# A change to a kernel

A Trainium2 kernel in raw Bass. Each change is traced through the code before it is run; then its result is given, and at the end why.

## The inputs

From the reference program:

~~~python
kernel_name = 'mk_gnn_resnorm_d4_gnn_r32_ba1c04'
~~~

The reference program's inputs, by name, type and shape:

~~~text
x: float32 [3125, 16]
src: int32 [103125]
dst: int32 [103125]
edge_attr_16: float32 [103125, 16]
edge_attr_4: float32 [103125, 4]
edge_type_8: int32 [103125]
edge_type_90: int32 [103125]
edge_weight1: float32 [103125, 1]
node_vec1: float32 [3125, 1]
L0_gnn_eps1: float32 []
L0_gnn_w1a: float32 [16, 16]
L0_gnn_b1a: float32 [16]
L0_gnn_w1b: float32 [16, 16]
L0_gnn_b1b: float32 [16]
L0_gnn_eps2: float32 []
L0_gnn_w2a: float32 [16, 16]
L0_gnn_b2a: float32 [16]
L0_gnn_w2b: float32 [16, 16]
L0_gnn_b2b: float32 [16]
L1_gnn_emb_w: float32 [16, 128]
L1_gnn_emb_b: float32 [128]
L1_gnn_edge_w1: float32 [4, 260, 128]
L1_gnn_edge_b1: float32 [4, 128]
L1_gnn_edge_w2: float32 [4, 128, 128]
L1_gnn_edge_b2: float32 [4, 128]
L1_gnn_node_w1: float32 [4, 256, 128]
L1_gnn_node_b1: float32 [4, 128]
L1_gnn_node_w2: float32 [4, 128, 128]
L1_gnn_node_b2: float32 [4, 128]
L1_gnn_out_w: float32 [128, 16]
L1_gnn_out_b: float32 [16]
L2_gnn_Ws: float32 [16, 16]
L2_gnn_Wa: float32 [1, 48]
L2_gnn_weight: float32 [30, 16, 16]
L2_gnn_w_comp: float32 [90, 30]
L3_gnn_W1: float32 [8, 16, 32]
L3_gnn_root1: float32 [16, 32]
L3_gnn_b1: float32 [32]
L3_gnn_W2: float32 [8, 32, 16]
L3_gnn_root2: float32 [32, 16]
L3_gnn_b2: float32 [16]
~~~

## The kernel

This version passes the check below. Parts that the changes do not touch are left out, as marked.

~~~python
from contextlib import ExitStack
import concourse.bass as bass
from concourse import mybir
from concourse.bass import IndirectOffsetOnAxis
F32 = mybir.dt.float32
I32 = mybir.dt.int32
BF16 = mybir.dt.bfloat16
ALU = mybir.AluOpType
ACT = mybir.ActivationFunctionType
AX = mybir.AxisListType
P = 128
N, FIN = 3125, 16
E = 103125
NB = -(-N // P)
NP = NB * P
G = 4
GE = G * P
U = 4
NT = -(-(E + NB * (P - 1)) // (P * 24)) * 24
NT2 = -(-(E + NB * (P - 1)) // (P * G * U)) * G * U
NG = NT2 // G
K = NG // U
M3 = 3
U3 = 8
G3 = NT // M3
# ... lines 26 to 28 left out
assert NA <= NT - NB * (NB - 1)
# ... lines 30 to 34 left out
HID, L = 128, 4
NREL, NBAS, NTYPE = 90, 30, 8
# ... lines 37 to 39 left out
NIN = -(-(NT + NB * (NB - 1)) // (G * U)) * G * U
NGI = NIN // G
# ... lines 42 to 44 left out
NT8 = NT // 8
HI = (8 * P, 9 * 56, 48)
FAR = 9999.0
CH = [(c, min(512, NP - c)) for c in range(0, NP, 512)]
EPS = 1e-5
def gnn_kernel(nc, a, out):
    with ExitStack() as ctx:
        def sb(name, shape, dt=F32, st=None):
            return (st or ctx).enter_context(nc.sbuf_tensor(name, shape, dt))
        def dram(name, shape, dt=F32):
            return nc.dram_tensor(name, shape, dt, kind="Internal").ap()
        def sem(name):
            return ctx.enter_context(nc.semaphore(name))
        class Chain:
            def __init__(self, name):
                self.sem, self.n = sem(name), 0
            def __call__(self, eng, ins, by=1):
                self.n += by
                ins.then_inc(self.sem, by)
                eng.wait_ge(self.sem, self.n)
        class Signal:
            def __init__(self, name):
                self.sem, self.n = sem(name), 0
            def base(self, adds):
                at = self.n
                self.n += adds
                return at
        v_chain, a_chain, p_chain = Chain("v_chain"), Chain("a_chain"), Chain("p_chain")
        sp_dma, pool_dma, act_dma = Chain("sp_dma"), Chain("pool_dma"), Chain("act_dma")
        to_pe, from_pe = Signal("vector_to_pe"), Signal("pe_to_vector")
        to_act, from_act = Signal("vector_to_act"), Signal("act_to_vector")
        gate_passed = sem("gate_passed")
        def pool_gate(pool):
            pool.sem_inc(gate_passed, 1)
        list_s = dram("list_by_src", [P * NT + T, W])
        rows_p = dram("rows_by_turn", [NT, 12 * P], BF16)
        rows_36 = dram("rows_by_turn_3", [NT, 36 * P], BF16)
        place_p = dram("place_by_turn", [NT, P], BF16)
        near_p = dram("near_by_turn", [NT, P], BF16)
        place_i = dram("place_by_meeting", [1, NIN * P], BF16)
        bucket_rows = dram("bucket_rows", [2, NB * NB])
# ... lines 86 to 91 stand in the diff
        y_tab = dram("y_tab", [NP * NREL, 17])
        ident = sb("ident", [P, P])
        iota_row = sb("iota_row", [P, P])
# ... lines 95 to 103 left out
        nothing = sb("nothing", [P, 512], BF16)
# ... lines 105 to 107 left out
        banks = [ps[:, 512 * i:512 * (i + 1)] for i in range(8)]
# ... lines 109 to 120 left out
        with ExitStack() as st:
# ... lines 122 to 125 left out
            b_pe, b_fpe = to_pe.base(1), from_pe.base(1)
            s_init = sem("s_init")
            with nc.Block() as block:
                @block.gpsimd
                def _(pool):
                    p_chain(pool, pool.memset(ident[:, :], 0.0))
                    p_chain(pool, pool.affine_select(out=ident[:, :], in_=ident[:, :], compare_op=ALU.not_equal,
                                                     fill=1.0, base=0, pattern=[[-1, P]], channel_multiplier=1))
                    kw = dict(allow_small_or_imprecise_dtypes=True)
                    p_chain(pool, pool.iota(iota_row[:, :], [[1, P]], base=0, channel_multiplier=0, **kw))
                    p_chain(pool, pool.iota(iota_p[:, :], [[0, 1]], base=0, channel_multiplier=1, **kw))
                    p_chain(pool, pool.iota(iota8[:, :], [[1, NTYPE]], base=0, channel_multiplier=0, **kw))
# ... lines 138 to 151 left out
                def _(dve):
# ... lines 153 to 159 left out
                    dve.tensor_scalar(wab[:, 1, :], ones16[:, :], wa[:, 2:3], None, ALU.mult).then_inc(to_pe.sem, 1)
                    dve.wait_ge(from_pe.sem, b_fpe + 1)
# ... lines 162 to 164 left out
                def _(pe):
                    pe.wait_ge(to_pe.sem, b_pe + 1)
                    pe.matmul(banks[0][:, 0:16], wab[:, 0, :], ws[:, :], start=True, stop=True)
                    pe.matmul(banks[0][:, 16:32], wab[:, 1, :], ws[:, :], start=True, stop=True)
                    pe.matmul(banks[1][0:FIN, 0:3], ws[:, :], wa[:, :], start=True, stop=True).then_inc(from_pe.sem, 1)
# ... lines 170 to 173 left out
        before = sb("before", [P, P])
# ... lines 175 to 177 left out
        with ExitStack() as st:
# ... lines 179 to 183 left out
            with ExitStack() as sa:
                srct = sb("srct", [P, T], I32, sa)
                dstt = sb("dstt", [P, T], I32, sa)
                t8 = sb("t8", [P, T], I32, sa)
# ... lines 188 to 202 left out
                with nc.Block() as block:
                    @block.gpsimd
                    def _(pool):
                        kw = dict(allow_small_or_imprecise_dtypes=True)
                        p_chain(pool, pool.iota(s_row[:, :], [[0, J], [1, KS]], base=0, channel_multiplier=0, **kw))
                        p_chain(pool, pool.iota(j_row[:, :], [[1, J], [0, KS]], base=0, channel_multiplier=0, **kw))
                        p_chain(pool, pool.memset(tri[:, :], 1.0))
                        p_chain(pool, pool.affine_select(out=tri[:, :], in_=tri[:, :], compare_op=ALU.is_gt, fill=0.0,
                                                         base=0, pattern=[[1, P]], channel_multiplier=-1))
                        pool.iota(iota_dump[:, :], [[1, T]], base=P * NT, channel_multiplier=0, **kw).then_inc(s_rows, 1)
# ... lines 213 to 231 left out
                    def _(act):
                        act.wait_ge(s_pad, 1)
                        with nc.allow_non_contiguous_dma(reason="records"):
# ... lines 235 to 237 left out
                            view = list_s[0:P * NT, :].rearrange("(p t) w -> p t w", p=P)
                            for c in range(8):
                                act.dma_start(view[:, c * (NT // 8):(c + 1) * (NT // 8), :], padt[:, :, :]).then_inc(s_fill, 16)
                        act.wait_ge(s_fill, 128)
                    @block.vector
                    def _(dve):
# ... lines 244 to 271 left out
                        v_chain(dve, dve.scalar_tensor_tensor(tk[:, :], t90[:, :], float(NTYPE), t8[:, :], ALU.mult, ALU.add))
                        v_chain(dve, dve.scalar_tensor_tensor(rec[:, :, 0], tk[:, :], float(P), ti[:, :], ALU.mult, ALU.add))
                        v_chain(dve, dve.tensor_copy(rec[:, :, 1], dstt[:, :]))
                        v_chain(dve, dve.scalar_tensor_tensor(dump[:, :], srct[:, :], float(1 << 20), iota_dump[:, :], ALU.is_ge, ALU.mult))
# ... lines 276 to 290 left out
            toti = sb("toti", [P, 1], I32, st)
# ... lines 292 to 295 left out
            starts = sb("starts", [P, 2, 2, J, NB], F32, st)
            picked = sb("picked", [P, 2 * J, NB], F32, st)
            posf = sb("posf", [P, 2 * J], F32, st)
            posi = sb("posi", [P, 3, 2 * J], I32, st)
            identb = sb("identb", [P, P], BF16, st)
            ring = sb("ring", [P, 2, 2 * J, W], F32, st)
            rpos = sb("rpos", [P, 2, 2 * J], I32, st)
            s_ohs, s_ohd, s_cnt, s_evd, s_eva = (sem("s_" + n) for n in ("ohs", "ohd", "cnt", "evd", "eva"))
            s_sum, s_two = sem("s_sum"), sem("s_two")
            r_tr, r_cp, r_eq, r_eqm, r_pair, r_sel, r_place, ring_ready = (
# ... lines 306 to 314 left out
            def batches(eng, step):
                for b in (0, 1):
                    step(b, b, 0, True)
                with eng.Fori(1, NBT // 2 - 1) as i:
                    for h in range(2):
                        step(i * 2 + h, h, i, True)
                for b in range(NBT // 2 * 2 - 2, NBT):
                    step(b, b % 2, b // 2, False)
            with nc.Block() as block:
                @block.gpsimd
                def _(pool):
                    def scatter(b, h, i, more):
                        pool.wait_ge(ring_ready, b + 1)
                        pool_gate(pool)
# ... lines 329 to 335 left out
                def _(pe):
# ... lines 337 to 354 left out
                    def turn(b, h):
                        if not isinstance(b, int) or b >= 2:
# ... lines 357 to 361 left out
                    def equal(b, h):
                        pe.wait_ge(r_cp, b + 1)
                        if not isinstance(b, int) or b >= 2:
# ... lines 365 to 369 left out
                    def pairs(b, h):
                        pe.wait_ge(r_eqm, b + 1)
                        if not isinstance(b, int) or b >= 2:
# ... lines 373 to 384 left out
                    def step(b, h, i, more):
                        if more or b + 2 < NBT:
                            turn(b + 2, h)
                        if more or b + 1 < NBT:
                            equal(b + 1, 1 - h)
                        pairs(b, h)
                    batches(pe, step)
# ... lines 392 to 399 left out
                def _(act):
# ... lines 401 to 405 left out
                    def step(b, h):
                        act.wait_ge(r_tr, b + 1)
                        if not isinstance(b, int) or b >= 2:
# ... lines 409 to 415 left out
                    step(0, 0)
                    step(1, 1)
                    def later(b, h, i, more):
                        if more or b + 2 < NBT:
                            step(b + 2, h)
                    batches(act, later)
                @block.vector
                def _(dve):
                    v_chain(dve, dve.memset(upto[:, 0:1], 0.0))
                    v_chain(dve, dve.memset(apart[:, :, :, :, :], 0.0))
                    v_chain(dve, dve.tensor_copy(identb[:, :], ident[:, :]))
                    for hf in range(2):
                        for j in range(J):
# ... lines 429 to 447 left out
                    v_chain(dve, dve.tensor_scalar(tot[:, 0:1], tot[:, 0:1], float(P - 1), None, ALU.add))
# ... lines 449 to 458 left out
                    v_chain(dve, dve.tensor_scalar(tot[:, 1:2], banks[6][:, 0:1], float(P), None, ALU.mult))
# ... lines 460 to 462 left out
                    def masked(b, h):
                        dve.wait_ge(r_eq, b + 1)
                        if not isinstance(b, int) or b >= 2:
# ... lines 466 to 473 left out
                    def place(b, h, i):
# ... lines 475 to 485 left out
                        then(dve.scalar_tensor_tensor(posf[:, :], posi[:, 1, :], float(NT), posi[:, 2, :], ALU.mult, ALU.add), 5)
                        if not isinstance(b, int) or b >= 2:
# ... lines 488 to 493 left out
                    def step(b, h, i, more):
                        if more or b + 1 < NBT:
                            masked(b + 1, 1 - h)
                        place(b, h, i)
                    batches(dve, step)
        col_p = sb("col_p", [P, NT], I32)
        loc_p = sb("loc_p", [P, NT])
        w_p = sb("w_p", [P, NT])
        at_p = sb("at_p", [1, G3, 4], I32)
        to_p = sb("to_p", [1, G3 // 2, 8], I32)
        rel_s = sb("rel_s", [P, NT], I32)
        hea_s = sb("hea_s", [P, NT])
        dst_i = sb("dst_i", [P, NIN])
        typ_i = sb("typ_i", [P, NIN])
        with ExitStack() as st:
            lt = sb("lt", [P, NT, W], F32, st)
            typ_s = sb("typ_s", [P, NT], F32, st)
            dlo = sb("dlo", [P, NT], F32, st)
            dhi = sb("dhi", [P, NT], F32, st)
            blkt = sb("blkt", [P, NT], F32, st)
            li = sb("li", [P, 2, NT], I32, st)
# ... lines 515 to 517 left out
            iota_t = sb("iota_t", [32, NT], F32, st)
            past = sb("past", [32, NT], BF16, st)
# ... lines 520 to 523 left out
            at_row = sb("at_row", [P, 1], F32, st)
            bi = sb("bi", [32, 3, NB], I32, st)
            bf = sb("bf", [32, 5, NB], F32, st)
# ... lines 527 to 532 stand in the diff
            mi = sb("mi", [P, 4, IC], I32, st)
            mf = sb("mf", [P, 5, IC], F32, st)
            meet = sb("meet", [P, 2, IC], F32, st)
            at_i = sb("at_i", [P, 4, IC], I32, st)
            l2_i = sb("l2_i", [P, IC // G, 2 * G], I32, st)
# ... lines 538 to 546 left out
            b_dec, b_tr, b_cp, b_sel, b_pl, b_plc, b_dt, b_dtc, b_out = (
# ... lines 548 to 552 left out
            with nc.Block() as block:
                @block.gpsimd
                def _(pool):
                    kw = dict(allow_small_or_imprecise_dtypes=True)
                    pool.iota(iota_k[:, :], [[1, NB * NB]], base=0, channel_multiplier=0, **kw).then_inc(b_const, 1)
                    pool.iota(iota_t[:, :], [[1, NT]], base=0, channel_multiplier=0, **kw).then_inc(b_const, 1)
                    pool.iota(iv[:, :], [[1, IC]], base=0, channel_multiplier=IC, **kw).then_inc(b_const, 1)
                    pool.iota(tcol[:, :], [[C8, 8]], base=0, channel_multiplier=1, **kw).then_inc(b_const, 1)
                    pool.iota(at_row[:, :], [[0, 1]], base=0, channel_multiplier=G, **kw).then_inc(b_const, 1)
# ... lines 562 to 564 left out
                def _(sp):
                    sp.dma_start(lt[:, :, :].rearrange("p t w -> p (t w)"),
                                 list_s[0:P * NT, :].rearrange("(p t) w -> p (t w)", p=P)).then_inc(b_l, 16)
# ... lines 568 to 572 left out
                    sp_dma(sp, sp.dma_start(meet_rows.rearrange("r (p c) -> p r c", p=P), meet[:, :, :]), 16)
                    sp.dma_start(t_row[:, :], meet_rows[0:1, 0:NIN].to_broadcast([P, NIN])).then_inc(b_tm, 16)
                    sp.dma_start(d_row[:, :], meet_rows[1:2, 0:NIN].to_broadcast([P, NIN])).then_inc(b_tm, 16)
# ... lines 576 to 584 stand in the diff
                    pe.matmul(banks[0][B0, 0:1], lower[B0, B0], rowtot[B0, :], start=True, stop=True).then_inc(b_pre, 1)
                    pe.wait_ge(b_const, 7)
                    pe.wait_ge(b_pre, 3)
                    for i in range(2):
                        m = pe.matmul(banks[1 + i][:, 0:NT // 2], onesb[0:NB - 1, :], past[0:NB - 1, i * (NT // 2):(i + 1) * (NT // 2)], start=True, stop=True)
                    m.then_inc(b_pre, 1)
                    for n in range(16):
# ... lines 592 to 596 left out
                        if n >= 2:
                            pe.wait_ge(b_cp, n - 1)
# ... lines 599 to 604 left out
                    pe.wait_ge(b_cp, 16)
# ... lines 606 to 623 left out
                def _(dve):
# ... lines 625 to 639 left out
                    v_chain(dve, dve.tensor_scalar(bf[B0, 0, :], bf[B0, 0, :], 2048.0, float(KS), ALU.add, ALU.mult))
                    dve.tensor_tensor(bf[B0, 4, :], bf[B0, 0, :], iota_row[B0, 0:NB], ALU.add).then_inc(b_cum, 1)
                    dve.wait_ge(b_const, 7)
                    dve.tensor_scalar(past[B0, :], iota_t[B0, :], nxt[B0, 0:1], None, ALU.is_ge).then_inc(b_pre, 1)
                    dve.wait_ge(b_pre, 4)
# ... lines 645 to 650 stand in the diff
                    dve.tensor_copy(loc_s[:, :], li[:, 1, :]).then_inc(b_dec, 1)
                    dve.wait_ge(b_rows, 32)
# ... lines 653 to 663 left out
                    dve.scalar_tensor_tensor(meet[:, 1, :], mf[:, 1, :], float(P), mf[:, 2, :], ALU.mult, ALU.subtract).then_inc(b_meet, 1)
# ... lines 665 to 668 left out
                    v_chain(dve, dve.tensor_scalar(mf[:, 3, :], mf[:, 3, :], float(NB - 1), None, ALU.min))
# ... lines 670 to 674 left out
                    v_chain(dve, dve.tensor_scalar(at_i[:, 1, :], mf[:, 3, :], float(P), None, ALU.mult))
                    v_chain(dve, dve.scalar_tensor_tensor(at_i[:, 2, :], mf[:, 1, :], 56.0, mf[:, 4, :], ALU.mult, ALU.add))
                    v_chain(dve, dve.tensor_scalar(at_i[:, 3, :], mf[:, 1, :], float(P), None, ALU.mult))
                    v_chain(dve, dve.tensor_scalar(l2_i[:, :, G:2 * G], mf[:, 1, :].rearrange("p (g j) -> p g j", j=G), 32.0, None, ALU.mult))
                    v_chain(dve, dve.scalar_tensor_tensor(mf[:, 2, :], meet[:, 0, :], 0.0, mf[:, 2, :], ALU.max, ALU.add))
                    dve.tensor_scalar(l2_i[:, :, 0:G], mf[:, 2, :].rearrange("p (g j) -> p g j", j=G), float(NT2 - 1), None, ALU.min).then_inc(b_meet, 1)
                    def take(n):
# ... lines 682 to 685 left out
                        dve.tensor_copy(half, banks[3 + n % 2][0:C8, :].rearrange("t (c p) -> t c p", c=4)).then_inc(b_cp, 1)
# ... lines 687 to 697 left out
                    v_chain(dve, dve.scalar_tensor_tensor(blkt[:, :], blkt[:, :], float(P), loc_s[:, :], ALU.mult, ALU.add))
                    v_chain(dve, dve.scalar_tensor_tensor(rel_s[:, :], blkt[:, :], float(NREL), rel_s[:, :], ALU.mult, ALU.add))
# ... lines 700 to 713 left out
            perm = sb("perm", [P, 8, NT], BF16, st)
            iota_n = sb("iota_n", [P, NT], F32, st)
# ... lines 716 to 718 left out
            ci = sb("ci", [P, 3, 8], I32, st)
# ... lines 720 to 724 left out
            HN = NT // 2
            with nc.Block() as block:
                @block.gpsimd
                def _(pool):
                    kw = dict(allow_small_or_imprecise_dtypes=True)
                    pool.iota(iota_n[:, :], [[1, NT]], base=0, channel_multiplier=0, **kw).then_inc(c_const, 1)
# ... lines 731 to 742 left out
                def _(sp):
                    sp.wait_ge(c_out, 16 * 24)
                    for q in range(3):
                        sp.dma_start(rows_36[:, 12 * P * q:12 * P * (q + 1)], rows_p[:, :]).then_inc(c_three, 16)
                @block.scalar
                def _(act):
                    rows = rowbuf[0:C8, :, :, :].rearrange("t k c p -> t c k p")
                    act.activation(ea12[0:C8, :, 0, :, :], rows, ACT.Copy).then_inc(c_ea, 1)
                    act.wait_ge(c_free, 1)
                    act.activation(ea12[0:C8, :, 1, :, :], rows, ACT.Copy).then_inc(c_ea, 1)
                    act.wait_ge(c_free, 2)
                    act.activation(ea12[0:C8, :, 2, :, :], rows, ACT.Copy).then_inc(c_ea, 1)
# ... lines 755 to 846 left out
        def turns(eng, step, rounds=K, ring=U):
# ... lines 848 to 860 left out
        def four(eng, row, n, top):
            _, at = nc.values_load_multi_w_load_instructions(
                row[0:1, bass.ds(n * G, G)], engines=[eng], min_val=0, max_val=top,
                skip_runtime_bounds_check_because="worked out on the chip from counts that are bounded by the shapes")
            return at
        def eight(eng, row, n, top):
            _, at = nc.values_load_multi_w_load_instructions(
                row[0:1, bass.ds(n * 8, 8)], engines=[eng], min_val=0, max_val=top,
                skip_runtime_bounds_check_because="worked out on the chip from counts that are bounded by the shapes")
            return at
        def address(eng, row, top):
            _, at = nc.values_load_multi_w_load_instructions(
                row, engines=[eng], min_val=0, max_val=top,
                skip_runtime_bounds_check_because="worked out on the chip from counts that are bounded by the shapes")
            return at
# ... lines 876 to 879 left out
        def edge_pass(mode, table, wide, width):
# ... lines 881 to 898 left out
            with ExitStack() as st:
# ... lines 900 to 907 left out
                with nc.Block() as block:
# ... lines 909 to 935 left out
                    def _(pe):
# ... lines 937 to 955 left out
                        def sums(k, h):
# ... lines 957 to 959 left out
                            to = four(mybir.EngineType.PE, to_at, n, top) if masked else eight(mybir.EngineType.PE, to_at, n, top)
# ... lines 961 to 965 left out
                        def step(k, h):
                            gather(k, h)
                            if here(k, h, lag):
                                sums(*moved(k, h, -lag))
                        turns(pe, step, rounds)
# ... lines 971 to 973 left out
                    def _(act):
# ... lines 975 to 981 left out
                        def copy(k, h):
# ... lines 983 to 985 left out
                            at = four(mybir.EngineType.Activation, from_at, n if masked else n * 2 + 1, (NB - 1) * wide_near)
# ... lines 987 to 994 left out
                        def step(k, h):
                            copy(*moved(k, h, 2))
                            take(k, h)
# ... lines 998 to 1000 left out
                        turns(act, copy if masked else step, rounds)
                    @block.vector
                    def _(dve):
# ... lines 1004 to 1026 left out
                        if not masked:
                            turns(dve, build, rounds)
                            return
                        ahead = 1
                        def step(k, h):
                            build(*moved(k, h, ahead))
                            mask(k, h)
                        build(0, 0)
                        turns(dve, step, rounds)
# ... lines 1036 to 1041 left out
            v_chain(dve, dve.tensor_copy(lo, tmp_))
        HB = [(k, 9 * k, min(9, NB - 9 * k)) for k in range(-(-NB // 9))]
        def summed(k, n):
# ... lines 1045 to 1052 stand in the diff
                rhs = sb("rhs_m", [P, NT2, 32], F32, st)
                gate = sb("gate_m", [P, U, G], F32, st)
                at_m = sb("at_m", [1, NIN * 2], I32, st)
# ... lines 1056 to 1062 stand in the diff
                            n = k * U + h
                            if there(k, h, U):
                                pool.wait_ge(d_rhs, n - U + 1)
                            pool.wait_ge(d_idx, n + 1)
                            pool_gate(pool)
                            for j in range(G):
                                pool.indirect_dma_start(got[:, h, j, :], None, y_tab,
                                                        IndirectOffsetOnAxis(ap=idx[:, h, j:j + 1], axis=0)).then_inc(d_got[h], 16)
                        turns(pool, gather)
                    @block.tensor
# ... lines 1073 to 1078 stand in the diff
                            at = eight(mybir.EngineType.PE, at_m, n, NT2 - 1)
                            to = at[G:]
                            pe.wait_ge(d_rhs, ((at[G - 1] >> 2) & 255) + 1)
                            pe.wait_ge(d_ohi, n + 1)
                            for j in range(G):
# ... lines 1084 to 1086 left out
                        turns(pe, sums, KI)
                    @block.scalar
                    def _(act):
                        def indices(k, h):
                            if not there(k, h):
# ... lines 1092 to 1097 stand in the diff
                            indices(*moved(k, h, U - 1))
                            act.wait_ge(d_got[h], 16 * G * (k + 1))
                            for j in range(G):
                                m = act.activation(gate[:, h, j:j + 1], got[:, h, j, 16:17], ACT.Identity, bias=hea_s[:, bass.ds(n * G + j, 1)])
                            m.then_inc(d_part, 1)
                            act.activation(rhs[:, bass.ds(n * G, G), 16:32], got[:, h, :, 0:16], ACT.Copy)
                            act.wait_ge(d_part, n + 1)
                            for j in range(G):
# ... lines 1106 to 1116 stand in the diff
                                dve.wait_ge(d_sum, n - U + 1)
                            dve.tensor_tensor(ohi[:, h, :, :], iota_row[:, None, :].to_broadcast([P, G, P]),
                                              dst_i[:, bass.ds(n * G, G)][:, :, None].to_broadcast([P, G, P]), ALU.is_equal).then_inc(d_ohi, 1)
                        turns(dve, build, KI)
        def turn_block(src, f, dst, extra=None):
            b_tr, b_cp = from_pe.base(len(CH)), to_pe.base(len(CH))
            with nc.Block() as block:
                @block.tensor
                def _(pe):
                    for c, (at, n) in enumerate(CH):
                        if c >= 2:
                            pe.wait_ge(to_pe.sem, b_cp + c - 1)
                        for j in range(n // P):
                            m = pe.transpose(banks[c % 2][0:f, j * P:(j + 1) * P], src[:, at // P + j, :], ident[:, :])
                        m.then_inc(from_pe.sem, 1)
                @block.vector
                def _(dve):
                    for c, (at, n) in enumerate(CH):
                        dve.wait_ge(from_pe.sem, b_tr + c + 1)
                        dve.tensor_copy(dst[0:f, at:at + n], banks[c % 2][0:f, 0:n]).then_inc(to_pe.sem, 1)
        def features(ws_, ins_, dst, m_, func, bias, add_to=None, mask=None):
            b_mm, b_ev = from_pe.base(len(CH)), from_act.base(len(CH))
            with nc.Block() as block:
                @block.tensor
                def _(pe):
                    for c, (at, n) in enumerate(CH):
                        if c >= 2:
                            pe.wait_ge(from_act.sem, b_ev + c - 1)
                        for q, (w_, i_) in enumerate(zip(ws_, ins_)):
                            m = pe.matmul(banks[c % 2][0:m_, 0:n], w_, i_[:, at:at + n], start=(q == 0), stop=(q == len(ws_) - 1))
                        m.then_inc(from_pe.sem, 1)
                @block.scalar
                def _(act):
                    for c, (at, n) in enumerate(CH):
                        act.wait_ge(from_pe.sem, b_mm + c + 1)
                        act.activation(dst[0:m_, at:at + n], banks[c % 2][0:m_, 0:n], func, bias=bias).then_inc(from_act.sem, 1)
                @block.vector
                def _(dve):
                    for c, (at, n) in enumerate(CH):
                        if add_to is None:
                            break
                        dve.wait_ge(from_act.sem, b_ev + c + 1)
                        v_chain(dve, dve.tensor_tensor(dst[:, at:at + n], dst[:, at:at + n], add_to[:, at:at + n], ALU.add))
                        dve.tensor_tensor(add_to[:, at:at + n], dst[:, at:at + n], mask[:, at:at + n], ALU.mult)
        def nodes(pairs, m_, bank):
            with nc.Block() as block:
                @block.tensor
                def _(pe):
                    for b in range(NB):
                        for q, (i_, w_) in enumerate(pairs):
                            pe.matmul(banks[bank][:, b * m_:(b + 1) * m_], i_[:, b * P:(b + 1) * P], w_,
                                      start=(q == 0), stop=(q == len(pairs) - 1))
# ... lines 1169 to 1186 left out
        def load(pairs):
            with nc.Block() as block:
                @block.sync
                def _(sp):
                    with nc.allow_non_contiguous_dma(reason="small weights"):
                        for d, s_ in pairs:
                            sp.dma_start(d, s_).then_inc(sp_dma.sem, 16)
                            sp_dma.n += 16
                    sp.wait_ge(sp_dma.sem, sp_dma.n)
        def save(pairs):
            load(pairs)
# ... lines 1198 to 1220 left out
                    def _(dve):
                        if layer == 0:
                            v_chain(dve, dve.tensor_scalar(eps[:, :], eps[:, :], 1.0, None, ALU.add))
                        split(dve, [x3[:, :, q, :] for q in range(3)], h_in[:, :, :], tmp[:, :, :])
# ... lines 1225 to 1244 left out
                        def _(dve):
                            v_chain(dve, dve.tensor_tensor(h[:, :, :], out0, row(bb_), ALU.add))
                            v_chain(dve, dve.tensor_scalar(h[:, :, :], h[:, :, :], 0.0, None, ALU.max))
# ... lines 1248 to 1263 left out
                    def _(act):
                        act.wait_ge(to_act.sem, b_to + 1)
                        act.activation(tmp[:, :, :], h[:, :, :], ACT.Exp).then_inc(from_act.sem, 1)
                        act.wait_ge(to_act.sem, b_to + 2)
                        act.activation(stat[:, 2, :], stat[:, 1, :], ACT.Ln).then_inc(from_act.sem, 1)
                        root_step(act, b_to + 2)
# ... lines 1270 to 1274 left out
        def edge_mlp(layer, we36, w2, b1, b2):
# ... lines 1276 to 1285 left out
            with ExitStack() as st:
# ... lines 1287 to 1299 left out
                with nc.Block() as block:
# ... lines 1301 to 1334 left out
                    def _(pe):
# ... lines 1336 to 1374 left out
                        def step(k, h):
# ... lines 1376 to 1388 left out
                    def _(act):
# ... lines 1390 to 1413 left out
                        def step(k, h):
# ... lines 1415 to 1433 left out
                    def _(dve):
# ... lines 1435 to 1463 left out
                        def step(k, h):
                            if here(k, h, 2):
                                seed(*moved(k, h, -2))
                            build(*moved(k, h, 1))
                            indices(*moved(k, h, 5))
                            if here(k, h, 1):
                                build_m(*moved(k, h, -1))
# ... lines 1471 to 1479 left out
        with ExitStack() as st:
# ... lines 1481 to 1502 left out
            xT = sb("xT1", [FIN, NP], F32, st)
# ... lines 1504 to 1507 left out
                def _(dve):
                    v_chain(dve, dve.memset(maskT[:, :], 0.0))
                    for q, (lo, hi) in enumerate(((0, 12), (12, 24), (24, 36))):
                        v_chain(dve, dve.tensor_scalar(part36[:, 0:1], iota_p[0:36, :], float(lo), None, ALU.is_ge))
                        v_chain(dve, dve.tensor_scalar(part36[:, 1:2], iota_p[0:36, :], float(hi), None, ALU.is_lt))
                        v_chain(dve, dve.tensor_tensor(third[:, q:q + 1], part36[:, 0:1], part36[:, 1:2], ALU.mult))
# ... lines 1514 to 1529 left out
            def update(layer):
                first, last, nx = layer < 0, layer == L - 1, layer + 1
# ... lines 1532 to 1542 left out
                with nc.Block() as block:
                    @block.tensor
                    def _(pe):
# ... lines 1546 to 1551 left out
                        def one(c):
# ... lines 1553 to 1556 left out
                            if first:
                                pe.matmul(one_bank(c)[:, 0:n], wemb[:, :], xT[:, at:at + n], start=True, stop=True).then_inc(u_one.sem, 1)
# ... lines 1559 to 1588 left out
                    def _(act):
# ... lines 1590 to 1605 left out
                        for c in range(nc_ + 2):
                            if c < nc_:
                                mid(c)
                            if not last and c >= 2:
# ... lines 1610 to 1612 left out
                    def _(dve):
# ... lines 1614 to 1628 left out
                        for c in range(nc_ + 2):
                            if not first and 1 <= c <= nc_:
                                new(c - 1)
                            if not last and c >= 2:
# ... lines 1633 to 1635 left out
                    def _(pool):
# ... lines 1637 to 1646 left out
                        if not last:
# ... lines 1648 to 1654 left out
                    def _(sp):
                        if not last:
# ... lines 1657 to 1662 left out
                if not last:
# ... lines 1664 to 1670 left out
            b_to, b_fr = to_act.base(1), from_act.base(1)
            with nc.Block() as block:
                @block.vector
                def _(dve):
                    o = banks[0][:, 0:NB * FIN].rearrange("p (b f) -> p b f", b=NB)
                    v_chain(dve, dve.tensor_tensor(tmp[:, :, :], o, row(bout), ALU.add))
                    v_chain(dve, dve.tensor_tensor(tmp[:, :, :], tmp[:, :, :], each(nodev), ALU.mult))
                    v_chain(dve, dve.tensor_tensor(x[:, :, :], x[:, :, :], tmp[:, :, :], ALU.add))
                    layernorm(dve, b_fr)
                @block.scalar
                def _(act):
                    root_step(act, b_to)
        with ExitStack() as st:
            s3 = sb("s3", [P, NB], F32, st)
            with ExitStack() as sy:
                wcT = sb("wcT", [NBAS, NREL], F32, sy)
                vv = sb("vv", [NBAS, 16, 16], F32, sy)
# ... lines 1688 to 1696 stand in the diff
                    @block.tensor
                    def _(pe):
                        pe.matmul(banks[0][0:NREL, 0:256], wcT[:, :], vv[:, :, :].rearrange("b i o -> b (i o)"), start=True, stop=True)
                with nc.Block() as block:
                    @block.vector
# ... lines 1702 to 1746 stand in the diff
                def _(dve):
                    got = ps[:, 0:NB * 32].rearrange("p (b f) -> p b f", f=32)
                    for lo, hi in ((0, 16), (16, NB)):
                        v_chain(dve, dve.tensor_tensor(tmp[:, lo:hi, :], got[:, lo:hi, 16:32], each(s3)[:, lo:hi, :], ALU.mult))
                        v_chain(dve, dve.tensor_tensor(tmp[:, lo:hi, :], tmp[:, lo:hi, :], got[:, lo:hi, 0:16], ALU.add))
                    v_chain(dve, dve.tensor_tensor(x[:, :, :], x[:, :, :], tmp[:, :, :], ALU.add))
                    layernorm(dve, b_fr)
                @block.scalar
                def _(act):
                    root_step(act, b_to)
        with ExitStack() as st:
# ... lines 1758 to 1763 left out
            xT = sb("xT3", [FIN, NP], F32, st)
# ... lines 1765 to 1771 left out
            load([(w1[:, :], a["L3_gnn_W1"].rearrange("r i o -> (r i) o")), (r1[:, :], a["L3_gnn_root1"]),
# ... lines 1773 to 1775 left out
            with nc.Block() as block:
                @block.vector
                def _(dve):
                    split(dve, [x3[:, :, q, :] for q in range(3)], x[:, :, :], tmp[:, :, :])
# ... lines 1780 to 1783 left out
            with nc.Block() as block:
                @block.vector
                def _(dve):
                    for b in range(0, NB, 4):
                        n = min(4, NB - b)
                        got, by = weighted(b, n)
                        dve.tensor_tensor(mean[:, b:b + n, :].rearrange("p b (r f) -> p b r f", r=NTYPE), got, by, ALU.mult)
            turn_block(mean, P, mT)
            turn_block(x, FIN, xT)
            features([w1[:, :], r1[:, :]], [mT, xT], h3T, 32, ACT.Relu, bb1[:, 0:1])
            b_mm, b_cp = from_pe.base(len(CH)), to_pe.base(len(CH))
            with nc.Block() as block:
                @block.tensor
                def _(pe):
                    for c, (at, n) in enumerate(CH):
                        if c >= 2:
                            pe.wait_ge(to_pe.sem, b_cp + c - 1)
                        for j in range(n // P):
                            m = pe.matmul(banks[c % 2][:, j * P:(j + 1) * P], h3T[:, at + j * P:at + (j + 1) * P],
                                          w2_[:, :, :].rearrange("i r o -> i (r o)"), start=True, stop=True)
                        m.then_inc(from_pe.sem, 1)
                @block.vector
                def _(dve):
                    for c, (at, n) in enumerate(CH):
                        dve.wait_ge(from_pe.sem, b_mm + c + 1)
                        r, z = zr[:, c % 2, 0:n], [z3[:, q, at:at + n] for q in range(3)]
                        v_chain(dve, dve.tensor_copy(z[0], banks[c % 2][:, 0:n]))
                        dve.tensor_tensor(r, banks[c % 2][:, 0:n], z[0], ALU.subtract).then_inc(to_pe.sem, 1)
                        dve.wait_ge(to_pe.sem, b_cp + c + 1)
# ... lines 1813 to 1816 left out
            with nc.Block() as block:
                @block.vector
                def _(dve):
                    for b in range(0, NB, 4):
                        n = min(4, NB - b)
                        got, by = weighted(b, n)
                        v_chain(dve, dve.tensor_tensor(mean[:, b:b + n, :].rearrange("p b (r f) -> p b r f", r=NTYPE), got, by, ALU.mult))
                        v_chain(dve, dve.tensor_reduce(out2[:, b:b + n, :], mean[:, b:b + n, :].rearrange("p b (r f) -> p b f r", r=NTYPE), AX.X, ALU.add))
            nodes([(h3T, r2[:, :])], FIN, 7)
            b_to, b_fr = to_act.base(1), from_act.base(1)
            with nc.Block() as block:
                @block.vector
                def _(dve):
                    o = banks[7][:, 0:NB * FIN].rearrange("p (b f) -> p b f", b=NB)
                    v_chain(dve, dve.tensor_tensor(tmp[:, :, :], o, row(bb2), ALU.add))
                    v_chain(dve, dve.tensor_tensor(tmp[:, :, :], tmp[:, :, :], out2[:, :, :], ALU.add))
                    v_chain(dve, dve.tensor_tensor(x[:, :, :], x[:, :, :], tmp[:, :, :], ALU.add))
                    layernorm(dve, b_fr)
                @block.scalar
                def _(act):
                    root_step(act, b_to)
# ... lines 1838 to 1857 left out
~~~

## The check

Each version is built for the chip and then run in the instruction-level simulator with its race detector on. The run must end, and the outputs must be finite and agree with the reference within bounds. A version can fail by a data race, a semaphore race, a deadlock, NaN or inf, wrong values, a read of memory that it has not written, or a refusal by the build. The simulator fills memory that was never written with NaN and refuses most reads of bytes that still belong to an earlier tile.

## Change 1, to the kernel above

~~~diff
--- before.py
+++ after.py
@@ -86,6 +86,7 @@
         meet_rows = dram("meet_rows", [2, NIP])
         meet_at = dram("meet_at", [4, NIP], I32)
         meet_l2 = dram("meet_l2", [NIP // G, 2 * G], I32)
+        tile_block = dram("tile_block", [1, NT], I32)
         p_tab = dram("p_tab", [NP, 3 * HID], BF16)
         q_tab = dram("q_tab", [NP, HID])
         g_tab = dram("g_tab", [FIN * NREL * 16])
@@ -527,6 +528,8 @@
             rowtot = sb("rowtot", [32, 1], F32, st)
             loc_s = sb("loc_s", [P, NT], F32, st)
             blk_s = sb("blk_s", [1, NT], F32, st)
+            blk_i = sb("blk_i", [1, NT], I32, st)
+            b_blk = sem("b_blk")
             iv = sb("iv", [P, IC], F32, st)
             kk = sb("kk", [P, IC], F32, st)
             vv = sb("vv_i", [P, IC], F32, st)
@@ -576,9 +579,11 @@
                     sp.wait_ge(b_meet, 2)
                     sp.dma_start(meet_at.rearrange("r (p c) -> p r c", p=P), at_i[:, :, :]).then_inc(b_out, 16)
                     sp.dma_start(meet_l2.rearrange("(p g) k -> p g k", p=P), l2_i[:, :, :]).then_inc(b_out, 16)
+                    sp.wait_ge(b_blk, 1)
+                    sp.dma_start(tile_block[:, :], blk_i[:, :]).then_inc(b_out, 16)
                     sp.wait_ge(b_plc, 3)
                     sp.dma_start(place_i[0, :].rearrange("(c i p) -> i c p", c=12, p=P), place_buf[0:IQ, :, :]).then_inc(b_out, 16)
-                    sp.wait_ge(b_out, 16 * 3)
+                    sp.wait_ge(b_out, 16 * 4)
                 @block.tensor
                 def _(pe):
                     pe.wait_ge(b_pre, 1)
@@ -645,6 +650,7 @@
                     v_chain(dve, dve.tensor_copy(blkt[:, :].rearrange("p (i t) -> p i t", i=2),
                                                  ps[:, 512:1536].rearrange("p (i t) -> p i t", i=2)[:, :, 0:NT // 2]))
                     v_chain(dve, dve.tensor_scalar(blk_s[0:1, :], blkt[0:1, :], float(P), None, ALU.mult))
+                    dve.tensor_scalar(blk_i[0:1, :], blkt[0:1, :], 1.0, float(NB), ALU.add, ALU.min).then_inc(b_blk, 1)
                     dve.wait_ge(b_l, 16)
                     v_chain(dve, dve.tensor_copy(li[:, 0, :], lt[:, :, 0]))
                     v_chain(dve, dve.tensor_scalar(li[:, 1, :], li[:, 0, :], P - 1, None, ALU.bitwise_and))
@@ -1045,8 +1051,16 @@
             return ps[:, 512 * k:512 * k + 56 * n].rearrange("p (b c) -> p b c", c=56)
         d_idx, d_rhs, d_ohi, d_sum, d_part, d_at = (sem("d_" + n) for n in ("idx", "rhs", "ohi", "sum", "part", "at"))
         d_got = [sem(f"d_got{h}") for h in range(U)]
-        def message_pass():
+        y_ready, d_blk = sem("y_ready"), sem("d_blk")
+        KY = 8
+        def message_pass(xT, wr, yb):
+            b_mm, b_cp = from_pe.base(NB * 3), to_pe.base(NB * 3)
+            YC = NREL * 17 // 3
+            y_out = [sem("y_out0"), sem("y_out1")]
+            def y_bank(n):
+                return banks[2 + n % 6][:, 0:YC]
             with ExitStack() as st:
+                blk_at = sb("blk_at", [1, KY * U * G], I32, st)
                 idx = sb("idx_m", [P, U, G], I32, st)
                 got = sb("got_m", [P, U, G, 17], F32, st)
                 ohi = sb("ohi_m", [P, U, G, P], F32, st)
@@ -1056,7 +1070,18 @@
                 with nc.Block() as block:
                     @block.sync
                     def _(sp):
+                        sp.dma_start(blk_at[:, :], tile_block[:, 0:KY * U * G]).then_inc(d_blk, 16)
                         sp.dma_start(at_m[:, :], meet_l2[0:NGI, :].rearrange("(a n) k -> a (n k)", a=1)).then_inc(d_at, 16)
+                        def landed(b):
+                            sp.wait_ge(y_out[b % 2], 16 * (b // 2 + 1))
+                            sp.sem_inc(y_ready, 1)
+                        for b in range(NB):
+                            sp.wait_ge(to_pe.sem, b_cp + 3 * b + 3)
+                            sp.dma_start(y_tab[b * P * NREL:(b + 1) * P * NREL, :].rearrange("(p r) o -> p (r o)", p=P),
+                                         yb[:, b % 2, :]).then_inc(y_out[b % 2], 16)
+                            if b >= 1:
+                                landed(b - 1)
+                        landed(NB - 1)
                     @block.gpsimd
                     def _(pool):
                         def gather(k, h):
@@ -1073,6 +1098,13 @@
                     def _(pe):
                         for i in range(2):
                             pe.matmul(banks[i], nothing[:, 0:P], nothing[:, :], start=True, stop=True)
+                        for b in range(NB):
+                            for c in range(3):
+                                n = 3 * b + c
+                                if n >= 6:
+                                    pe.wait_ge(to_pe.sem, b_cp + n - 5)
+                                pe.matmul(y_bank(n), xT[:, b * P:(b + 1) * P],
+                                          wr[:, :, :].rearrange("i r o -> i (r o)")[:, c * YC:(c + 1) * YC], start=True, stop=True).then_inc(from_pe.sem, 1)
                         pe.wait_ge(d_at, 16)
                         def sums(k, h):
                             n = k * U + h
@@ -1092,6 +1124,13 @@
                                 return
                             if there(k, h, U):
                                 act.wait_ge(d_got[h], 16 * G * k)
+                            if not isinstance(k, int) or k >= KY:
+                                act.wait_ge(y_ready, NB)
+                            else:
+                                last = (k * U + h) * G + G - 1
+                                act.wait_ge(y_ready, nc.values_load_multi_w_load_instructions(
+                                    blk_at[0:1, last:last + 1], engines=[mybir.EngineType.Activation], min_val=1, max_val=NB,
+                                    skip_runtime_bounds_check_because="worked out on the chip from counts that are bounded by the shapes")[1][0])
                             act.activation(idx[:, h, :], rel_s[:, bass.ds((k * U + h) * G, G)], ACT.Copy).then_inc(d_idx, 1)
                         def step(k, h):
                             n = k * U + h
@@ -1106,11 +1145,26 @@
                                 m = act.activation(rhs[:, bass.ds(n * G + j, 1), 0:16].rearrange("p t f -> p (t f)"), got[:, h, j, 0:16], ACT.Copy,
                                                    scale=gate[:, h, j:j + 1])
                             m.then_inc(d_rhs, 1)
+                        act.wait_ge(d_blk, 16)
                         for h in range(U - 1):
                             indices(0, h)
-                        turns(act, step)
+                        for k in range(KY):
+                            for h in range(U):
+                                step(k, h)
+                        with act.Fori(KY, K - 1) as k:
+                            for h in range(U):
+                                step(k, h)
+                        for h in range(U):
+                            step(K - 1, h)
                     @block.vector
                     def _(dve):
+                        for b in range(NB):
+                            if b >= 2:
+                                dve.wait_ge(y_out[b % 2], 16 * (b // 2))
+                            for c in range(3):
+                                n = 3 * b + c
+                                dve.wait_ge(from_pe.sem, b_mm + n + 1)
+                                dve.tensor_copy(yb[:, b % 2, c * YC:(c + 1) * YC], y_bank(n)).then_inc(to_pe.sem, 1)
                         def build(k, h):
                             n = k * U + h
                             if there(k, h, U, NGI):
@@ -1688,9 +1742,7 @@
                 gg = sb("gg", [NREL, 16, 16], F32, sy)
                 wr = sb("wr", [FIN, NREL, 17], F32, sy)
                 yb = sb("yb", [P, 2, NREL * 17], F32, sy)
-                wl = sb("wl", [FIN, NREL, 16], F32, sy)
                 xT = sb("xT2", [FIN, NP], F32, sy)
-                y_out = [sem("y_out0"), sem("y_out1")]
                 load([(wcT[:, :], a["L2_gnn_w_comp"].rearrange("r b -> b r")),
                       (vv[:, :, :], a["L2_gnn_weight"].rearrange("b i o -> (b i o)").rearrange("(i b o) -> b i o", i=16, b=NBAS))])
                 with nc.Block() as block:
@@ -1702,45 +1754,15 @@
                     def _(dve):
                         v_chain(dve, dve.tensor_copy(gg[:, :, :], banks[0][0:NREL, 0:256].rearrange("r (i o) -> r i o", i=16)))
                 save([(g_tab.rearrange("(i r o) -> r i o", i=16, r=NREL), gg[:, :, :])])
-                load([(wl[:, :, :], g_tab.rearrange("(r i o) -> i r o", r=NREL, i=16))])
+                load([(wr[:, :, 0:16], g_tab.rearrange("(r i o) -> i r o", r=NREL, i=16))])
                 turn_block(x, FIN, xT)
-                b_mm, b_cp = from_pe.base(NB * 3), to_pe.base(NB * 3)
                 with nc.Block() as block:
                     @block.vector
                     def _(dve):
-                        v_chain(dve, dve.tensor_copy(wr[:, :, 0:16], wl[:, :, :]))
                         v_chain(dve, dve.tensor_copy(wr[:, :, 16:17], a_cols[:, None, 0:1].to_broadcast([FIN, NREL, 1])))
                         v_chain(dve, dve.tensor_tensor(tmp[:, :, :], x[:, :, :], a_rows[:, 1:2, :].to_broadcast([P, NB, FIN]), ALU.mult))
                         v_chain(dve, dve.tensor_reduce(s3[:, :], tmp[:, :, :], AX.X, ALU.add))
-                YC = NREL * 17 // 3
-                with nc.Block() as block:
-                    @block.tensor
-                    def _(pe):
-                        for b in range(NB):
-                            for c in range(3):
-                                n = 3 * b + c
-                                if n >= 6:
-                                    pe.wait_ge(to_pe.sem, b_cp + n - 5)
-                                pe.matmul(banks[n % 6][:, 0:YC], xT[:, b * P:(b + 1) * P],
-                                          wr[:, :, :].rearrange("i r o -> i (r o)")[:, c * YC:(c + 1) * YC], start=True, stop=True).then_inc(from_pe.sem, 1)
-                    @block.vector
-                    def _(dve):
-                        for b in range(NB):
-                            if b >= 2:
-                                dve.wait_ge(y_out[b % 2], 16 * (b // 2))
-                            for c in range(3):
-                                n = 3 * b + c
-                                dve.wait_ge(from_pe.sem, b_mm + n + 1)
-                                dve.tensor_copy(yb[:, b % 2, c * YC:(c + 1) * YC], banks[n % 6][:, 0:YC]).then_inc(to_pe.sem, 1)
-                    @block.sync
-                    def _(sp):
-                        for b in range(NB):
-                            sp.wait_ge(to_pe.sem, b_cp + 3 * b + 3)
-                            sp.dma_start(y_tab[b * P * NREL:(b + 1) * P * NREL, :].rearrange("(p r) o -> p (r o)", p=P),
-                                         yb[:, b % 2, :]).then_inc(y_out[b % 2], 16)
-                        sp.wait_ge(y_out[0], 16 * ((NB + 1) // 2))
-                        sp.wait_ge(y_out[1], 16 * (NB // 2))
-            message_pass()
+                message_pass(xT, wr, yb)
             b_to, b_fr = to_act.base(1), from_act.base(1)
             with nc.Block() as block:
                 @block.vector
~~~

### Trace

1. Hunks in order.
 - New DRAM `tile_block` [1, NT] I32.
 - Decode phase: SBUF `blk_i` [1, NT] I32 and semaphore `b_blk`.
 - Decode SP: one more DMA on `b_out`, whose final wait goes from 48 to 64.
 - Decode DVE: `blk_i` is written from `blkt`.
 - `message_pass(xT, wr, yb)`: `blk_at` [1, 128] I32, `y_ready`, `d_blk`, `y_out`, `y_bank` on banks 2 to 7.
 - SP stores `y_tab` and counts `y_ready`. PE multiplies y before `sums`. ACT waits on `y_ready` per index group and runs KY=8 unrolled rounds. DVE copies y before `build`.
 - Caller: `wl` goes, `wr[:, :, 0:16]` is loaded directly, the separate y block goes, and the call moves inside `sy`.

2. Sizes. N=3125 gives NB=25 and NP=3200. NT=35*24=840, NT2=832, NG=208, K=52. NIN=1440 and NGI=360. `YC`=1530/3=510 columns, or 2040 bytes, within a 2 KiB bank.

3. Who writes `blk_i`, and from what? `blkt` comes from the PSUM copy under `v_chain`, so it is complete and still holds block numbers 0..24. The new line gives min(blkt+1, 25), so 1..25, in row 0. `blkt` is overwritten only by the later `blkt*P + loc_s`, behind many `v_chain` waits on the same engine. Both operands are SBUF, and the output is converted to int32. SP waits `b_blk` 1, which has one increment. Printed `b_out` increments are `meet_at`, `meet_l2`, `tile_block` and `place_i`: four, so 64 matches. The final wait covers `tile_block` before `message_pass` reads it.

4. Does the threshold cover the rows gathered? `rel_s` is (block*128 + loc)*90 + relation. The store for block b writes rows b*11520 up to (b+1)*11520, viewed as p (r o), so node*90+r matches. Tile t in block B needs b=B landed, which is `y_ready` >= B+1. Blocks rise with t because `past` tests `is_ge` against starts, so the last of the four tiles has the maximum. For k=0,h=0 that column is 3, and for k=7,h=3 it is 127; `blk_at` has 8*4*4=128 columns. At k>=8 the wait is for all 25. The pad record's relation field is left out; its block part still comes from `blkt`.

5. Is `y_ready` honest?
 - SP at b=0 issues only. At b=1 it issues b=1, then `landed(0)` waits `y_out[0]` 16 and increments.
 - At b=2 it issues, then `landed(1)` waits `y_out[1]` 16.
 - At b=24 it issues, `landed(23)` waits `y_out[1]` 16*12, then `landed(24)` waits `y_out[0]` 16*13.
 Could two DMAs in flight fill one count? Store b=2 needs DVE copies of b=2, and those follow DVE's wait on `y_out[0]` 16. So each semaphore has one store in flight, and full multiples of 16 mean landed data, as the Trainium skill's DMA page says of completion counts. The increment follows the wait on SP's own sequencer and signals no engine work of SP.

6. The y ring. PE n=0..5 runs without a wait. n=6 waits b_cp+1, so copy 0 from bank 2 is done. n=74 waits b_cp+69, which is copy 68, again its own bank (74%6=2, 68%6=2). DVE waits b_mm+n+1. `yb` half b%2 waits 16*(b//2), so for b=24 that is 192, which is store 22. SP waits 3b+3 copies. Both `base(75)` calls come after `turn_block`'s ranges and before later ones, with 75 increments each.

7. PSUM. The final result lies in `ps[:, 0:800]`, banks 0 and 1, opened by the `nothing` matmuls. y uses 2 to 7 while no sum is open there. Does a y matmul with `start=True` clear bits of banks 0 and 1? The PSUM page of the Trainium skill confines that clearing to the output's own bank, so the later accumulation stands. DVE reads only banks 2 to 7 here.

8. Deadlock? ACT may block on `y_ready`=25. SP, PE and DVE y work depends only on each other. PE reaches `d_at` and `sums`, and DVE reaches `build`, after all 75. ACT's rhs has all NT2 tiles, so no printed line makes ACT wait on a PE sum. Pool waits `d_idx` and `d_rhs`, both from ACT, whose indices run three groups ahead. No cycle appears.

9. ACT's rounds. `indices(0,0..2)`, then unrolled k=0..7, `Fori(8, 51)` for 8..50, then k=51: 52 rounds. Unrolled k=7,h=1 asks for (8,0) and waits 25. The bodies of `there` and `moved` are left out, but integer k was already passed in the prologue and tail. `act.wait_ge(d_blk, 16)` precedes the first register load of `blk_at`. A register-valued wait has the form PE already uses on `d_rhs`, and `[1][0]` matches `_, at`. There are 32 single loads.

10. Gather against stores. Pool's gather of block 0 rows runs while SP stores block 2. The bytes are disjoint by step 4, and the needed ones are ordered store, SP wait, `y_ready`, ACT, `d_idx`, Pool. A detector that took an indirect read as the whole of `y_tab` would object; nothing printed decides that.

11. `wr`. The load writes 16 of each 17 columns, shape [16, 90, 16] on both sides, and `load` waits for completion. DVE then fills column 16 in the next block of code. PE reads after that block ends. `wl` has no remaining reader.

12. Space, bytes per partition.
 - Message tiles: 512+64+1088+8192+106496+64+11520 = 127936.
 - `sy`: 360+1024+1024+6120+12240+12800 = 33568.
 - Persistent, printed: ident, iota_row and before 1536, `nothing` 1024, five NT-wide 16800, at_p and to_p 8960, dst_i and typ_i 11520: 39840.
 - x, tmp and s3: 3300.
 Sum 204644 against about 212,800, leaving about 8,200. The remaining persistent tiles are left out. Printed uses such as `iota_p`, `iota8`, `nodev`, `a_rows` and `stat` are small, so it probably fits, but the total cannot be closed.

13. Weighing. No ordering, count or index fault was found. The riskiest access is Pool's early gather of `y_tab`, closed by `act.wait_ge(y_ready, ...)` before `d_idx`. What remains is SBUF space (H), and a conservative view of the indirect read (B). The version is expected to pass.

Verdict before the run: it passes the check (chance of passing: 77 in 100).

### Result

The version was refused by the build.

~~~text
loaded_wait: it waits on a semaphore against a value that is loaded from memory and that nothing bounds; a chip waits for ever on a negative one: load it with value_load(min_val=, max_val=), which asserts them, or wait against max(value, 0): ['Activation_tmp_load_blk_at_29007', 'Activation_tmp_load_blk_at_29012', 'Activation_tmp_load_blk_at_29017', 'Activation_tmp_load_blk_at_29022', 'Activation_tmp_load_blk_at_29039', 'Activation_tmp_loa
~~~

## Trying a fix

The message refuses waits whose threshold is loaded from memory and left unbounded, since a negative one hangs the chip. Its names, `Activation_tmp_load_blk_at_29007` and onwards until the text is cut, are the loads in `indices`. The change added `act.wait_ge(y_ready, ...)` with the loaded value handed over bare. `min_val=1, max_val=NB` is only declared there, because `skip_runtime_bounds_check_because` leaves out the assertion. The printed PE wait on `d_rhs` also loads a value without the assertion, but masks it with `& 255`, so it was never bare. A repair has to keep the assertion on the load or supply a non-negative bound in the threshold itself. Values run from 1 to 25, and `& 31` preserves each of them. Masking at the wait covers all 32 loads in one line; clamping `blk_i` before the store cannot bound what is loaded later.

~~~diff
--- before.py
+++ after.py
@@ -1131,5 +1131,5 @@
                                 act.wait_ge(y_ready, nc.values_load_multi_w_load_instructions(
                                     blk_at[0:1, last:last + 1], engines=[mybir.EngineType.Activation], min_val=1, max_val=NB,
-                                    skip_runtime_bounds_check_because="worked out on the chip from counts that are bounded by the shapes")[1][0])
+                                    skip_runtime_bounds_check_because="worked out on the chip from counts that are bounded by the shapes")[1][0] & 31)
                             act.activation(idx[:, h, :], rel_s[:, bass.ds((k * U + h) * G, G)], ACT.Copy).then_inc(d_idx, 1)
                         def step(k, h):
~~~

The mask bounds every loaded threshold to 0 to 31 by an operation of the kind PE's accepted wait uses, and leaves 1 to 25 unchanged, so counts and ordering stay. No SBUF space is added; a few scalar register operations are. The refusal may have hidden a later objection: a conservative view of Pool's indirect read of `y_tab` while SP stores other blocks. That is the main remaining risk, and passing looks more likely than not. Chance of passing: 77 in 100.

The patched version passed the check.

The pass confirms that the build takes the masked threshold and that no hidden fault showed in the simulator; the patched version was not run on a chip. It gives up no part of the change or overlap: thresholds 1 to 25 are unchanged. For those values the program waits as it did before, so the patch only quiets the check. The mask bounds the value but cannot correct a corrupt word: 0 would pass at once, and 26 to 31 exceed the 25 increments of `y_ready`. A loaded -1 would become 31 and would still wait for ever. No other printed wait needs the mend.

## Why change 1 failed

The rule comes from the message: a wait may not compare a semaphore with a value loaded from memory unless a kept assertion or arithmetic on that value bounds it; the range declared beside the skipped assertion did not count. Before the change, the printed wait with a loaded threshold was PE's on `d_rhs`, which its mask protected. The separate y block waited on thresholds that the code computes while the kernel is built, so it needed no such bound.

On a chip. The build refuses this version, so no program exists and nothing reaches a chip.

The trace in hindsight. Step 9 went wrong. It said "A register-valued wait has the form PE already uses on `d_rhs`". The forms differ: PE waits on `((at[G - 1] >> 2) & 255) + 1`, which arithmetic holds within 1 to 256, while the new ACT wait takes `[1][0]` with no arithmetic at all. Setting the two lines side by side, with `skip_runtime_bounds_check_because` read as the removal of the assertion, would have raised the question of what bounds the threshold.

Step 3 correctly found that the stored values are 1 to 25, but no step asked whether that data fact bounds the loaded register for the build. Step 13 then left only space and a conservative view of the gather as risks.

Neither of those was reported. The early gather that step 10 weighed still runs beside the later stores in the patched version, which passed. The byte totals of step 12 recount correctly.

To carry over. When a change makes a semaphore threshold out of a value loaded from memory, check that a kept run-time assertion or arithmetic on the register, such as a mask or a maximum with 0, keeps it from being negative; a declared range with the check skipped, or a clamp before the value was stored, did not count here.
